# Transformer layer: attention, then a feed-forward block with gated LoRA experts

A Trainium2 kernel in Tile, and a series of changes to it. Each change is traced through the code, then its result is given.

The kernel first records every step as an `Op` in a `Plan`: each operation names the tiles it reads, writes and holds, and it depends on the recorded writers of its reads and readers of its writes. `plan.order()` turns the record into one sequence, and `for o in done: o.fn()` issues the instructions in that sequence under `tc.manual_schedule()`, with the framework adding the semaphores. The loop over `b` interleaves the scores of one batch with the layernorm, transposes and projections of the next. `values`, `attend` and `feed` work on units of two 128-token chunks. The products of `project`, of `values` and of the `wi` and `wo` weights run on float32r high and low halves through `three`; matrix products accumulate in the `"sc"` and `"w"` PSUM tiles, which the scalar and vector engines read out.

## The inputs

The reference program's inputs, by name, type and shape:

~~~text
L0_attn_x: float32 [8, 512, 256]
L0_attn_w_in: float32 [768, 256]
L0_attn_b_in: float32 [768]
L0_attn_w_out: float32 [256, 256]
L0_attn_b_out: float32 [256]
L0_ffn_gate_W: float32 [8, 256]
L0_ffn_gate_b: float32 [8]
L0_ffn_wi_W: float32 [1024, 256]
L0_ffn_wi_b: float32 [1024]
L0_ffn_wo_W: float32 [256, 1024]
L0_ffn_wo_b: float32 [256]
L0_ffn_lora_A: float32 [8, 4, 256]
L0_ffn_lora_B: float32 [8, 1024, 4]
~~~

## The kernel

This version passes the check below. Parts that the changes do not touch are left out, as marked.

~~~python
import heapq
from contextlib import ExitStack
import numpy as np
import concourse.bass as bass
import concourse.tile as tile
from concourse import mybir
from concourse._compat import with_exitstack
from concourse.masks import make_identity
F32 = mybir.dt.float32
F32R = mybir.dt.float32r
AF = mybir.ActivationFunctionType
ALU = mybir.AluOpType
AX = mybir.AxisListType
P = 128
H = 16
HD = 16
NE = 8
R = 4
EPS = 1e-5
SCALE = 0.25
PE, ACT, DVE, POOL, DMA = "PE", "ACT", "DVE", "POOL", "DMA"
class Tile:
    def __init__(self, plan, pool, shape, dtype, tag, bufs, name, inorder):
        self.plan, self.args = plan, (pool, list(shape), dtype, tag, bufs, name)
        self.slot = (id(pool), tag)
        self.order = None
        if inorder:
            self.order = plan.count.get(self.slot, 0)
            plan.count[self.slot] = self.order + 1
        plan.bufs[self.slot] = bufs
        self.real, self.writers, self.readers, self.left, self.end = None, [], [], 0, 0.0
        self.taken = False
    def __call__(self):
        if self.real is None:
            pool, shape, dtype, tag, bufs, name = self.args
            self.real = pool.tile(shape, dtype, tag=tag, bufs=bufs, name=name)
        return self.real
class Op:
    __slots__ = ("eng", "cost", "share", "lag", "fn", "urgency", "tiles", "after", "deps", "ready", "n", "group")
class Plan:
    def __init__(self):
        self.ops, self.count, self.bufs = [], {}, {}
        self.at = 0.0
    def tile(self, pool, shape, dtype, tag, bufs, name, inorder=True):
        return Tile(self, pool, shape, dtype, tag, bufs, name, inorder)
    def op(self, eng, cost, fn, reads=(), writes=(), holds=(), share=1.0, lag=0.0, behind=()):
        o = Op()
        o.eng, o.cost, o.share, o.lag = eng, cost, share, lag
        o.fn, o.n = fn, len(self.ops)
        o.urgency = self.at
        o.group = None
        deps = set(behind)
        for t in reads:
            deps.update(t.writers)
        for t in writes:
            deps.update(t.readers)
        deps.discard(o)
        o.deps, o.after, o.ready = len(deps), [], 0.0
        for d in deps:
            d.after.append(o)
        for t in reads:
            t.readers.append(o)
        for t in writes:
            t.writers.append(o)
        o.tiles = list(dict.fromkeys([*reads, *writes, *holds]))
        for t in o.tiles:
            t.left += 1
        self.ops.append(o)
        return o
    def spread(self, first, base, key):
        ops = self.ops[first:]
        w0, w1 = WIN[key]
        for i, o in enumerate(ops):
            if o.group is None:
                o.group = (key, base, i / len(ops))
                o.urgency = base + w0 + (w1 - w0) * i / len(ops)
    def order(self):
        events, avail = [], {e: [] for e in HOP}
        free = {e: 600.0 for e in HOP}
        live, turn = {}, {}
        done = []
        busy, window, slow = {}, 0, True
        for o in self.ops:
# ... lines 84 to 170 left out
):
    nc = tc.nc
    B, L, D = x.shape
    NC = L // P
    ND = D // P
    F = wi.shape[2]
    NF = F // P
    NG = 2
    NP = 4
    GA = NE + NE * R
    KL = lb.shape[0]
    ER = NE * R
    const = ctx.enter_context(tc.tile_pool(name="const", bufs=1))
    io = ctx.enter_context(tc.tile_pool(name="io", bufs=XB))
    work = ctx.enter_context(tc.tile_pool(name="work", bufs=2))
    unit = ctx.enter_context(tc.tile_pool(name="unit", bufs=2))
    small = ctx.enter_context(tc.tile_pool(name="small", bufs=2))
    ps_s = ctx.enter_context(tc.tile_pool(name="ps_s", bufs=1, space=bass.MemoryType.PSUM))
    ps_w = ctx.enter_context(tc.tile_pool(name="ps_w", bufs=1, space=bass.MemoryType.PSUM))
    plan = Plan()
    def f32(t):
        return t.bitcast(F32)
    def flat(t):
        n = len(t.shape) - 1
        if n == 1:
            return t
        names = "abcdef"[:n]
        return t.rearrange(f"p {' '.join(names)} -> p ({' '.join(names)})")
    def act(n, sbuf=0, small=0):
        return n / 1.2 + (110 if sbuf else 72) + 72 * small
    def dve(n, fast=1.0, small=0):
        return n * 1.0417 * fast + 67 + 60 * small
    def pool(n, two=0):
        return n * (2.08 if two else 0.87) + (175 if two else 140)
    def mm(n, times=1):
        return (max(n / 2.208, 108) + 2.5) * times
    def const_tile(shape, dtype, name, parts=1):
        return plan.tile(const, shape, dtype, name, 1, name)
    def fill(t, value, sel=lambda t: t, eng=POOL, cost=37):
        e = nc.gpsimd if eng == POOL else nc.vector
        plan.op(eng, cost, lambda: e.memset(sel(t()), value), writes=[t])
    xts = {}
    behind = [0.0]
    def landing(size):
        behind[0] = max(0.0, behind[0] + size / DMA_RATE - DMA_COST)
        return DMA_DELAY + size / DMA_RATE + behind[0]
    def load_x(b):
        t = xts[b] = plan.tile(io, [P, NC, D], F32, "xt", XB, f"xt_{b}")
        m = X0 if b == 0 else NC
        for c in range(0, NC, m):
            plan.op(
                DMA, DMA_COST,
                lambda c=c: nc.sync.dma_start(
                    out=t()[:, c : c + m],
                    in_=x[b].rearrange("(p c) d -> p c d", c=NC)[:, c : c + m],
                ),
                writes=[t], lag=landing(m * P * D * 4),
            )
    def load(name, src, shape=None, rows=P, place=None):
        shape = shape or list(src.shape)
        if place is None:
            t = const_tile(shape, F32, name)
        else:
            t = plan.tile(place[0], shape, F32, *place[1:], name)
        plan.op(
            DMA, DMA_COST, lambda: nc.sync.dma_start(out=t()[:rows], in_=src), writes=[t],
            lag=landing(rows * np.prod(src.shape[1:]) * 4),
        )
        return t
    def on_all_partitions(name, src):
        return load(name, src.partition_broadcast(P), [P, src.shape[0]])
    def split(hi, lo, src, pick_hi, pick_lo, pick, n, engs, behind=()):
        e_hi, e_lo = engs
        def high():
            if e_hi == POOL:
                nc.gpsimd.tensor_scalar(pick_hi(), pick(), 1.0, 0.0, ALU.mult, ALU.add)
            elif e_hi == DVE:
                nc.vector.tensor_copy(pick_hi(), pick())
            else:
                nc.scalar.activation(pick_hi(), pick(), AF.Copy)
        def low():
            e = nc.gpsimd if e_lo == POOL else nc.vector
            e.tensor_tensor(pick_lo(), pick(), f32(pick_hi()), ALU.subtract)
        plan.op(
            e_hi, {POOL: pool(n), DVE: dve(n, 0.5), ACT: act(n, 1)}[e_hi], high,
            reads=[src], writes=[hi], holds=[lo], behind=behind,
        )
        plan.op(e_lo, pool(n, 1) if e_lo == POOL else dve(n), low, reads=[src, hi], writes=[lo])
    def fetch(name, src, *places):
        fs = flat(src).rearrange("p (c d) -> p c d", d=D)
        return [
            load(f"{name}_{i}", fs[:, 2 * i : 2 * i + 2], [P, 2, D], place=places[i % len(places)])
            for i in range(fs.shape[1] // 2)
        ]
    def weight(name, shape, parts, engs):
        hi = const_tile(shape, F32R, f"{name}h")
        lo = const_tile(shape, F32R, f"{name}l")
        for i, t in enumerate(parts):
            s = slice(512 * i, 512 * (i + 1))
            split(
                hi, lo, t, lambda s=s: flat(hi())[:, s], lambda s=s: flat(lo())[:, s],
                lambda t=t: flat(t()), 512, engs, [state[0]["stats"]],
            )
        return hi, lo
    ident = const_tile([P, P], F32, "ident")
    plan.op(POOL, 500, lambda: make_identity(nc, ident()), writes=[ident])
    mhalf = const_tile([P, NC], F32, "mhalf")
    fill(mhalf, -0.5)
    rank = const_tile([P, NE], F32, "rank")
    for e in range(NE):
        fill(rank, float(NE - e), lambda t, e=e: t[:, e : e + 1])
    axs_sb = []
    for i in range(2):
        t = const_tile([P, 2 * P], F32R, f"axs{i}")
        fill(t, 1.0, lambda t: f32(t[3 * ER : 4 * ER]), DVE, 274)
        axs_sb.append(t)
    def split_ps(hi, lo, ps, how, pick_hi, pick_lo, n, bias=None, relu=False, name=""):
        func = AF.Relu if relu else AF.Identity
        def kw():
            return {} if bias is None else {"bias": bias()}
        small_ = 0 if bias is None else 1
        if how == "A":
            plan.op(
                ACT, act(n, 0, small_),
                lambda: nc.scalar.activation(pick_hi(), flat(ps()), func, **kw()),
                reads=[ps], writes=[hi], holds=[lo],
            )
            def low():
                src, h = flat(ps()), f32(pick_hi())
                if relu:
                    nc.vector.scalar_tensor_tensor(
                        pick_lo(), src, 0.0, h, ALU.max, ALU.subtract
                    )
                elif bias is None:
                    nc.vector.tensor_tensor(pick_lo(), src, h, ALU.subtract)
                else:
                    nc.vector.scalar_tensor_tensor(
                        pick_lo(), src, bias(), h, ALU.add, ALU.subtract
                    )
            plan.op(DVE, dve(n, 1, small_), low, reads=[ps, hi], writes=[lo])
        else:
            full = plan.tile(work, [P, n], F32, "full", FB, f"full_{name}", False)
            plan.op(
                ACT, act(n, 0, small_),
                lambda: nc.scalar.activation(full(), flat(ps()), func, **kw()),
                reads=[ps], writes=[full], holds=[hi, lo],
            )
            split(
                hi, lo, full, pick_hi, pick_lo, lambda: full(), n,
                ({"B": POOL, "D": DVE, "F": ACT}[how], POOL),
            )
    def layernorm(src, sel, n, pool_, tag, bufs, name, eng=POOL, at_once=None):
        m = at_once or n
        st = plan.tile(small, [P, n, nc.vector.BN_STATS_DIM], F32, "st", 4, f"st_{name}", False)
        mv = plan.tile(small, [P, n, nc.vector.BN_AGGR_DIM], F32, "mv", 4, f"mv_{name}", False)
        for c in range(n):
            plan.op(
                DVE, 335, lambda c=c: nc.vector.bn_stats(st()[:, c, :], sel()[:, c, :]),
                reads=[src], writes=[st],
            )
        for c in range(n):
            plan.op(
                DVE, 75, lambda c=c: nc.vector.bn_aggr(mv()[:, c, :], st()[:, c, :]),
                reads=[st], writes=[mv],
            )
        few = HOW["few"]
        fe = {POOL: nc.gpsimd, DVE: nc.vector}[few]
        nr = plan.tile(small, [P, 2, n], F32, "nr", 4, f"nr_{name}", False)
        plan.op(
            few, 235 if few == POOL else 70,
            lambda: fe.tensor_scalar(nr()[:, 1, :], mv()[:, :, 1], 1.0, EPS, ALU.mult, ALU.add),
            reads=[mv], writes=[nr],
        )
        state[0].setdefault("stats", plan.op(
            POOL, 355 + 165 * n,
            lambda: nc.gpsimd.tensor_tensor(
                nr()[:, 1, :], nr()[:, 1, :], mhalf()[:, :n], ALU.pow
            ),
            reads=[nr, mhalf], writes=[nr],
        ))
        if eng == POOL:
            plan.op(
                few, 235 if few == POOL else 70,
                lambda: fe.tensor_scalar(
                    nr()[:, 0, :], mv()[:, :, 0], -1.0, 0.0, ALU.mult, ALU.add
                ),
                reads=[mv], writes=[nr],
            )
        e = nc.gpsimd if eng == POOL else nc.vector
        dsts = []
        for c0 in range(0, n, m):
            dst = plan.tile(pool_, [P, m, D], F32, tag, bufs, f"ln_{name}_{c0}")
            for c in range(c0, c0 + m):
                def apply(c=c, dst=dst, c0=c0):
                    r = nr()[:, 1, c : c + 1]
                    to, x_ = dst()[:, c - c0, :], sel()[:, c, :]
                    if eng == POOL:
                        e.tensor_scalar(to, x_, nr()[:, 0, c : c + 1], r, ALU.add, ALU.mult)
                    else:
                        e.tensor_scalar(to, x_, mv()[:, c, 0:1], r, ALU.subtract, ALU.mult)
                plan.op(
                    eng, 540 if eng == POOL else 323, apply, reads=[src, nr, mv], writes=[dst]
                )
            dsts.append(dst)
        return dsts
    def transposed(src, n, name, holds):
        ps = plan.tile(ps_w, [P, ND, n * P], F32, "w", PB, f"pst_{name}", False)
        def go():
            for dc in range(ND):
                for c in range(n):
                    nc.tensor.transpose(
                        ps()[:, dc, c * P : (c + 1) * P],
                        src()[:, c, dc * P : (dc + 1) * P],
                        ident(),
                    )
        plan.op(PE, 220 * n, go, reads=[src, ident], writes=[ps], holds=holds)
        return ps
    def three(ps, wh, wl, xh, xl, start=True, stop=True):
        terms = [
            (w, xx)
            for k in range(len(wh))
            for w, xx in ((wh[k], xh[k]), (wh[k], xl[k]), (wl[k], xh[k]))
        ]
        for i, (w, xx) in enumerate(terms):
            nc.tensor.matmul(
                ps, w, xx, start=start and i == 0, stop=stop and i == len(terms) - 1
            )
    state = [{} for _ in range(B)]
    def units(b):
        return (0, 1), (2, 3)
    def prepare(b):
        st = state[b]
        xh = plan.tile(work, [P, ND, L], F32R, "xnh", XNB, f"xnh_{b}")
        xl = plan.tile(work, [P, ND, L], F32R, "xnl", XNB, f"xnl_{b}")
        e = LN0 if b == 0 else POOL
        if LN4 or b == 0 and LN40:
            xns = layernorm(
                xts[b], lambda: xts[b](), NC, work, "xn", XNN, f"x_{b}", e, at_once=2
            )
        else:
            xns = []
        for h in range(2):
            if len(xns) <= h:
                xns += layernorm(
                    xts[b], lambda h=h: xts[b]()[:, 2 * h : 2 * h + 2], 2, work, "xn", XNN,
                    f"x_{b}_{h}", e,
                )
            xn = xns[h]
            ps = transposed(xn, 2, f"xn_{b}_{h}", [xh, xl])
            toks = slice(h * 2 * P, (h + 1) * 2 * P)
            how = HOW["xn"]
            plan.op(
                ACT, act(512),
                lambda ps=ps, toks=toks: nc.scalar.activation(
                    xh()[:, :, toks], ps(), AF.Identity
                ),
                reads=[ps], writes=[xh], holds=[xl],
            )
            plan.op(
                DVE, dve(512),
                lambda ps=ps, toks=toks: nc.vector.tensor_tensor(
                    xl()[:, :, toks], ps(), f32(xh()[:, :, toks]), ALU.subtract
                ),
                reads=[ps, xh], writes=[xl],
            )
        st["x"] = xh, xl
    def project(b, g):
        st = state[b]
        xh, xl = st["x"]
        for t in range(2):
            ps = plan.tile(ps_w, [P, L], F32, "w", PB, f"psqk_{b}_{g}_{t}", False)
            hl = plan.tile(work, [P, 2, L], F32R, "hl", HLB, f"hl_{b}_{g}_{t}")
            for dc in range(ND):
                plan.op(
                    PE, mm(L, 3),
                    lambda ps=ps, dc=dc, t=t: three(
                        ps(), [wqk_h()[:, dc, t, g, :]], [wqk_l()[:, dc, t, g, :]],
                        [xh()[:, dc, :]], [xl()[:, dc, :]], start=dc == 0, stop=dc == ND - 1,
                    ),
                    reads=[xh, xl, wqk_h, wqk_l] + ([ps] if dc else []), writes=[ps], holds=[hl],
                )
            split_ps(
                hl, hl, ps, HOW["qk"] if b else HOW["qk0"],
                lambda hl=hl: hl()[:, 0, :], lambda hl=hl: hl()[:, 1, :], L,
                bias=lambda t=t: bqk_sb()[:, t, g : g + 1], name=f"qk_{b}_{g}_{t}",
            )
            st["hl", g, t] = hl
    def lay_out_k(b, p):
        st = state[b]
        g, j = divmod(p, NP)
        i0 = 2 * HD * j
        hl = st["hl", g, 1]
        rows = plan.tile(work, [P, L], F32R, "rows", RB, f"rows_{b}_{p}")
        for i in range(2):
            plan.op(
                DMA, ROW_COST,
                lambda i=i: nc.sync.dma_start(
                    out=f32(rows()[i::2, :]), in_=f32(hl()[i0 : i0 + 2 * HD])
                ),
# ... lines 470 to 472 left out
    def lay_out_q(b, p, cs):
# ... lines 474 to 478 left out
        if two_by_two(b, cs):
            q = plan.tile(unit, [P, 2, n], F32R, "x1", X1B, f"q_{b}_{p}")
            for i in range(2):
                def go(i=i, i0=2 * HD * j):
                    part = f32(hl()[i0 : i0 + 2 * HD])[:, i : i + 1, toks]
                    nc.sync.dma_start(
                        out=f32(q()[i::2, 0]), in_=part.to_broadcast([2 * HD, 2, n])
                    )
# ... lines 487 to 491 left out
        for e in range(2):
            for i in range(2):
                def go(e=e, i=i, i0=HD * (2 * j + e)):
                    part = f32(hl()[i0 : i0 + HD])[:, i : i + 1, toks]
                    nc.sync.dma_start(
                        out=f32(q()[64 * e + i : 64 * e + 64 : 2, e, :n]),
                        in_=part.to_broadcast([HD, 2, n]),
                    )
                plan.op(DMA, ROW_COST, go, reads=[hl], writes=[q], lag=Q_DELAY)
        st["q", p, cs] = q
    def two_by_two(b, cs):
        return BOTH and b == 0 and 0 in cs
    def scores(b, cs, p, t0):
# ... lines 505 to 507 left out
        for c in range(len(cs)):
            u, i = divmod(cs[c], 2)
            if p == 0 and i == 0:
                st["esum", u] = plan.tile(work, [P, 2, H], F32, "esum", 4, f"esum_{b}_{u}")
            esum = st["esum", u]
            cols = slice(c * P, (c + 1) * P)
            now = t0 + c
            def at(what, e=0):
                plan.ops[-1].group = (what, now + e / 2, 0.0)
                plan.ops[-1].urgency = now + e / 2 - PRI[what]
            scs = []
            for e in range(2):
                scs.append(plan.tile(ps_s, [P, L], F32, "sc", SB, f"sc_{b}_{p}_{cs[c]}_{e}"))
                def product(sc=scs[e], q=q, k=k, cols=cols, e=e):
                    nc.tensor.matmul(sc(), q()[:, e, cols], k(), start=True, stop=True)
                if not both:
                    plan.op(PE, SC_COST, product, reads=[q, k], writes=[scs[e]])
                    at("mm", e)
            if both:
                def products(scs=scs, q=q, k=k, cols=cols):
                    for e, sc in enumerate(scs):
                        rows = slice(64 * e, 64 * (e + 1))
                        nc.tensor.matmul(
                            sc(), q()[rows, 0, cols], k()[rows], start=True, stop=True
                        )
                plan.op(PE, BOTH_COST, products, reads=[q, k], writes=scs, share=0.5)
                at("mm")
            for e, sc in enumerate(scs):
                nmax = plan.tile(small, [P, 1], F32, "nmax", 8, f"nmax_{b}_{p}_{cs[c]}_{e}")
# ... lines 537 to 553 left out
    def quick(b, u):
        soon = (b, u) in QUICK
        return (END, DVE) if soon else (HOW, POOL)
    def values(b, u):
# ... lines 558 to 563 left out
        v = st["v", u] = plan.tile(unit, [P, ND, n * P], F32, "v", VB, f"v_{name}")
        psv = plan.tile(ps_w, [P, ND, n * P], F32, "w", PB, f"psv_{name}", False)
        for m in range(ND):
            def product(m=m, rows=slice(m * P, (m + 1) * P)):
                three(
                    psv()[:, m, :],
                    [wv_h()[:, dc, rows] for dc in range(ND)],
                    [wv_l()[:, dc, rows] for dc in range(ND)],
                    [sxh()[:, dc, cols] for dc in range(ND)],
                    [sxl()[:, dc, cols] for dc in range(ND)],
                )
# ... lines 575 to 586 left out
    def attend(b, u):
# ... lines 588 to 594 left out
        asum = plan.tile(small, [P, n, H], F32, "asum", 2, f"asum_{name}")
# ... lines 596 to 606 left out
        wide = plan.tile(unit, [P, n, D], F32, "wide", 1, f"wide_{name}")
# ... lines 608 to 617 left out
        o = plan.tile(work, [P, n * D], F32, "full", FB, f"o_{name}", False)
        oh = plan.tile(unit, [P, ND, n * P], F32R, "oh", OB, f"oh_{name}")
        ol = plan.tile(unit, [P, ND, n * P], F32R, "ol", OB, f"ol_{name}")
# ... lines 621 to 629 left out
        y = plan.tile(unit, [P, n, D], F32, "y", 1, f"y_{name}")
        psy = plan.tile(ps_w, [P, n, D], F32, "w", PB, f"psy_{name}", False)
# ... lines 632 to 659 left out
        xh = plan.tile(unit, [P, ND, n * P], F32R, "x2h", X2B, f"x2h_{name}")
        xl = plan.tile(unit, [P, ND, n * P], F32R, "x2l", X2B, f"x2l_{name}")
# ... lines 662 to 666 left out
        psga = plan.tile(ps_w, [P, 4 * P], F32, "w", PB, f"psg_{name}", False)
        def psg():
            t = psga()[:, : 2 * n * GA]
            return t.rearrange("p (t c m) -> p t c m", t=2, c=n)
        def gate():
            for c in range(n):
                cols = slice(c * P, (c + 1) * P)
                for dc in range(ND):
                    nc.tensor.matmul(
                        psg()[:, :, c], xh()[:, dc, cols], wga_hl()[:, dc], start=dc == 0, stop=False
                    )
                    nc.tensor.matmul(
                        psg()[:, 0, c], xl()[:, dc, cols], wga_hl()[:, dc, 0],
                        start=False, stop=dc == ND - 1,
                    )
        gated = plan.op(PE, 444 * n, gate, reads=[xh, xl, wga_hl], writes=[psga])
        ga = plan.tile(small, [P, n, NE], F32, "ga", 2, f"ga_{name}")
        best = plan.tile(small, [P, n], F32, "best", 2, f"best_{name}")
        first = plan.tile(small, [P, n], F32, "first", 2, f"first_{name}")
        pick = plan.tile(small, [P, 2, n, NE], F32, "pick", 2, f"pick_{name}")
        ax2 = plan.tile(small, [P, 2, n, ER], F32, "ax2", 2, f"ax2_{name}")
        ax = plan.tile(small, [P, n, ER], F32, "ax", 2, f"ax_{name}")
        ax3 = plan.tile(small, [P, n, 3, ER], F32R, "ax3", 2, f"ax3_{name}")
        def part(t, *c):
            return psg()[(slice(None), t, *(c or (slice(None),)), slice(NE))]
        plan.op(
# ... lines 693 to 751 left out
        else:
            plan.op(
                DVE, 135,
                lambda: nc.vector.tensor_copy(
                    ax3()[:, :, :2], ax().unsqueeze(2).to_broadcast([P, n, 2, ER])
                ),
                reads=[ax], writes=[ax3],
            )
        ae = nc.gpsimd if HOW["ax"] == POOL else nc.vector
        plan.op(
            HOW["ax"], 283 if HOW["ax"] == POOL else 135,
# ... lines 763 to 765 left out
        def turned():
            for c in range(n):
                nc.tensor.transpose(
                    psga()[: 3 * ER, (4 - n + c) * P : (5 - n + c) * P],
                    f32(ax3()[:, c]).rearrange("p t m -> p (t m)"), ident(),
                )
        plan.op(PE, 110 * n, turned, reads=[ax3, ident], writes=[psga])
        axs = axs_sb[u % 2]
        plan.op(
            ACT, act(n * P),
            lambda: nc.scalar.activation(axs()[: 3 * ER, : n * P], psga()[: 3 * ER, (4 - n) * P :], AF.Copy),
            reads=[psga], writes=[axs],
        )
        st["fed", u] = xh, xl, gated, axs, x1
    def feed(b, u):
        st = state[b]
        cs = units(b)[u]
        n = len(cs)
        name = f"{b}_{cs[0]}"
        how, eng = quick(b, u)
        ve = nc.vector if eng == DVE else nc.gpsimd
        xh, xl, gated, axs, x1 = st["fed", u]
        hh, hl = [], []
        for f2 in range(NF // 2):
            ps = plan.tile(ps_w, [P, 2, n * P], F32, "w", PB, f"psh_{name}_{f2}", False)
            a = plan.tile(work, [P, 2, n * P], F32R, "hTh", HB, f"hTh_{name}_{f2}")
            c = plan.tile(work, [P, 2, n * P], F32R, "hTl", HB, f"hTl_{name}_{f2}")
            for i in range(2):
                def go(ps=ps, i=i, f2=f2):
                    fs = slice((2 * f2 + i) * P, (2 * f2 + i + 1) * P)
                    three(
                        ps()[:, i, :],
                        [wi_h()[:, dc, fs] for dc in range(ND)],
                        [wi_l()[:, dc, fs] for dc in range(ND)],
                        [xh()[:, dc, :] for dc in range(ND)],
                        [xl()[:, dc, :] for dc in range(ND)],
                        start=i == 0, stop=False,
                    )
                plan.op(
                    PE, mm(n * P, 6), go,
                    reads=[xh, xl, wi_h, wi_l] + ([ps] if i else []), writes=[ps],
                    holds=[a, c], behind=[gated],
                )
            def experts(ps=ps, f2=f2):
                for i in range(2):
                    fs = slice((2 * f2 + i) * P, (2 * f2 + i + 1) * P)
                    nc.tensor.matmul(
                        ps()[:, i, :], lbs()[:KL, fs], axs()[:KL, : n * P],
                        start=False, stop=i == 1,
                    )
            plan.op(PE, mm(n * P, 2), experts, reads=[ps, lbs, axs], writes=[ps])
            split_ps(
                a, c, ps, how["h"][f2], lambda a=a: flat(a()), lambda c=c: flat(c()), n * D,
                relu=True, name=f"h_{name}_{f2}",
            )
            hh.append(a)
            hl.append(c)
        z = plan.tile(unit, [P, n, D], F32, "z", 1, f"z_{name}")
        psz = plan.tile(ps_w, [P, n, D], F32, "w", PB, f"psz_{name}", False)
        for i in range(n):
            cols = slice(i * P, (i + 1) * P)
            for f2 in range(NF // 2):
                plan.op(
                    PE, mm(D, 6),
                    lambda i=i, f2=f2, cols=cols: three(
                        psz()[:, i, :],
                        [hh[f2]()[:, k, cols] for k in range(2)],
                        [hl[f2]()[:, k, cols] for k in range(2)],
                        [wo_h()[:, 2 * f2 + k, :] for k in range(2)],
                        [wo_l()[:, 2 * f2 + k, :] for k in range(2)],
                        start=(f2 == 0), stop=(f2 == NF // 2 - 1),
                    ),
                    reads=[hh[f2], hl[f2], wo_h, wo_l] + ([psz] if i or f2 else []),
                    writes=[psz], holds=[z],
                )
        plan.op(
            DVE, dve(n * D),
            lambda: nc.vector.tensor_tensor(
                z(), psz(), wob_sb().unsqueeze(1).to_broadcast([P, n, D]), ALU.add
            ),
            reads=[psz, wob_sb], writes=[z],
        )
        (res,) = layernorm(z, lambda: z(), n, unit, "res", RSB, f"z_{name}", eng)
        plan.op(
            eng, pool(n * D, 1) if eng == POOL else dve(n * D),
            lambda: ve.tensor_tensor(res(), x1(), res(), ALU.add),
            reads=[x1, res], writes=[res],
        )
        plan.op(
            DMA, DMA_COST,
            lambda: nc.sync.dma_start(
                out=out[b].rearrange("(p c) d -> p c d", c=NC)[:, cs[0] : cs[0] + n],
                in_=res(),
            ),
            reads=[res], lag=DMA_DELAY,
        )
    NPR = H // 2
    STEPS = 2 * NPR
    def during(base, key, what, *args):
        first = len(plan.ops)
        r = what(*args)
        plan.spread(first, base, key)
        return r
    ones = const_tile([P, P], F32R, "ones")
    def warm_up():
        fill(ones, 1.0, f32, DVE, 135)
        ps = plan.tile(ps_s, [P, L], F32, "sc", SB, "psu")
        def go():
            rhs = ones().unsqueeze(1).to_broadcast([P, 2, P])
            nc.tensor.matmul(ps()[:, : 2 * P], ones(), rhs, start=True, stop=True)
        for i in range(WARM):
            plan.op(PE, mm(2 * P), go, reads=[ones], writes=[ps])
    q_rows = [const_tile([P, 2, QW * P], F32R, f"q{i}") for i in range(QB)]
    turn = [0]
    def blank():
        for q in q_rows:
            fill(q, 0.0, lambda t: f32(t[64:, 0]), POOL, 290)
            fill(q, 0.0, lambda t: f32(t[:64, 1]), POOL, 290)
    def fetch_first():
        parts = [
            load(f"wqk_{dc}", wqk[:, dc], [P, 2, NG, P], place=(work, "full", FB))
            for dc in range(ND)
        ]
        return load("bqk", bqk), parts
    during(-9000, "first", load_x, 0)
    wqk_in = during(-8990, "first", fetch_first)
    during(5000, "warm", warm_up)
    during(0, "blank", blank)
    def first_weights():
        bq, parts = wqk_in
        h = const_tile([P, ND, 2, NG, P], F32R, "wqkh")
        lo = const_tile([P, ND, 2, NG, P], F32R, "wqkl")
        for dc in range(ND):
            t = parts[dc]
# ... lines 900 to 933 left out
    def gate_weights():
# ... lines 935 to 950 left out
        for f0 in range(0, F, 512):
            fs = slice(f0, f0 + 512)
            hi = plan.tile(work, [P, 512], F32R, "full", FB, f"lbh_{f0}", False)
# ... lines 954 to 965 left out
            )
        return hl, gate_b, s
    wga_hl, gb_sb, lbs = during(0, "gate", gate_weights)
    wi_h, wi_l = during(0, "wi", weight, "wi", wi.shape, wi_in, (POOL, POOL))
    wo_h, wo_l = during(0, "wo", weight, "wo", wo.shape, wo_in, (POOL, POOL))
    wob_sb = during(0, "consts", on_all_partitions, "wob", wob)
    for b in range(B):
        t = 2 * STEPS * b
        if b + 2 < B:
            behind[0] = 0.0
            during(t, "load", load_x, b + 2)
        apart = units(b) if b in APART else [(0, 1, 2, 3)]
        for i, cs in enumerate(apart):
            for p in range(NPR):
                at = t + STEPS * i + p * len(cs)
                during(at if b or i else at - 6000, "q" if b or i else "q0", lay_out_q, b, p, cs)
                scores(b, cs, p, at)
        if b + 1 < B:
            during(t, "prepare", prepare, b + 1)
            for g in range(NG):
                during(t, f"project{g}", project, b + 1, g)
                for p in range(NP * g, NP * (g + 1)):
                    n = 2 if b + 1 in APART else 4
                    during(t + n * p, "k", lay_out_k, b + 1, p)
        for u in range(len(units(b))):
            tu = t + STEPS * (u if b in APART else 1)
            left = 2 * B - 1 - (2 * b + u)
            k = f"_{left}" if left < 3 else f"_first{u}" if b == 0 else f"{u}"
            during(tu, "v" + (k if b == 0 else ""), values, b, u)
            during(tu, "attend" + k, attend, b, u)
            during(tu, "feed" + k, feed, b, u)
    done = plan.order()
    with tc.manual_schedule():
        for o in done:
            o.fn()
WIN = {'first': (0.0, 1.0),
 'warm': (0.0, 1.0),
 'blank': (1754.62, 428.97),
 'wqk0': (0.0, 1.0),
 'loads': (-3247.57, -1785.07),
 'prepare0': (0.0, 1.0),
 'project00': (0.0, 1.0),
 'k0': (869.83, 872.2),
 'project01': (-80.96, 797.7),
 'x1': (-1690.74, -453.95),
 'wv': (1410.34, 1443.08),
 'consts': (1359.24, 1797.98),
# ... lines 1013 to 1040 left out
PRI = {'mm': 2715.94,
 'max': -1972.8,
 'exp': -301.43}
HOW = {'few': 'POOL',
# ... lines 1045 to 1051 left out
END = {'o': 'E', 'x2': 'A', 'h': 'ABAA'}
QUICK = (0, 0), (7, 1)
HOP = {
    PE: {PE: 0.0, None: 197.0},
    ACT: {POOL: 175.0, None: 152.0},
    DVE: {POOL: 155.0, None: 127.0},
    POOL: {POOL: 96.0, None: 70.0},
    DMA: {None: 70.0},
}
DMA_COST = 440.0
DMA_RATE = 260.0
ROW_COST = 635.0
Q_DELAY = 2150.0
K_DELAY = 2750.0
SC_COST = 240.0
BOTH_COST = 450.0
BOTH = True
APART = 0, 1, 2, 3, 4, 5, 6, 7
QW = 2
CLOCK = 3413.0
IDLE = 0.42
DMA_DELAY = 1700.0
X0 = 2
LN0 = 'DVE'
LN4 = True
LN40 = True
XNN = 2
W0LO = 'DVE'
WARM = 100
XB = 4
HLB = 6
RB = 8
QB = 6
FB = 2
HB = 4
SB = 5
PB = 3
XNB = 2
VB = 2
OB = 1
X1B = 3
X2B = 2
RSB = 1
def _k_major(w):
    n, k = w.shape
    return w.T.reshape(k // P, P, n).transpose(1, 0, 2)
def _laid_out(L0_attn_x, L0_attn_w_in, L0_attn_b_in, L0_attn_w_out, L0_attn_b_out,
              L0_ffn_gate_W, L0_ffn_gate_b, L0_ffn_wi_W, L0_ffn_wi_b, L0_ffn_wo_W, L0_ffn_wo_b,
              L0_ffn_lora_A, L0_ffn_lora_B):
    D = L0_attn_x.shape[-1]
    F = L0_ffn_wi_W.shape[0]
    w_in = L0_attn_w_in.reshape(H, 3, HD, D)
    b_in = L0_attn_b_in.reshape(H, 3, HD)
    wqk = w_in[:, :2].swapaxes(0, 1)
    bqk = b_in[:, :2].swapaxes(0, 1).reshape(2, 2, P)
    lb = L0_ffn_lora_B.transpose(0, 2, 1).reshape(-1, F)
    low = np.zeros((3 * NE * R + 2, 1), np.float32)
# ... lines 1109 to 1126 left out
def kernel(**inputs):
# ... lines 1128 to 1131 left out
    for name, a in _laid_out(**{k: np.asarray(v) for k, v in inputs.items()}).items():
        a = np.ascontiguousarray(a)
        arrays[f"in_{name}"] = a
        args.append(
            nc.dram_tensor(
# ... lines 1137 to 1139 left out
    args.append(
        nc.dram_tensor("out", arrays["in_x"].shape, F32, kind="ExternalOutput").ap()
# ... lines 1142 to 1146 left out
~~~

## The check

Each version is built for the chip and then run in the instruction-level simulator with its race detector on. The run must end, and the outputs must be finite and agree with the reference within bounds. A version can fail by a data race (a PSUM bank conflict among them), a semaphore race, a deadlock, NaN or inf, wrong values, a read of memory that it has not written, or a refusal by the build. The simulator fills memory that was never written with NaN and refuses most reads of bytes that still belong to an earlier tile. Tile gives a tile its slot at its first write; tiles of one tag take their slots in the order in which the code first writes them, while other ready work may be reordered; a deadlock over slots is found when the kernel is built.

## Change 1, to the kernel above

~~~diff
--- before.py
+++ after.py
@@ -319,7 +319,7 @@
                 hi, lo, full, pick_hi, pick_lo, lambda: full(), n,
                 ({"B": POOL, "D": DVE, "F": ACT}[how], POOL),
             )
-    def layernorm(src, sel, n, pool_, tag, bufs, name, eng=POOL, at_once=None):
+    def layernorm(src, sel, n, pool_, tag, bufs, name, eng=POOL, at_once=None, into=None):
         m = at_once or n
         st = plan.tile(small, [P, n, nc.vector.BN_STATS_DIM], F32, "st", 4, f"st_{name}", False)
         mv = plan.tile(small, [P, n, nc.vector.BN_AGGR_DIM], F32, "mv", 4, f"mv_{name}", False)
@@ -359,9 +359,9 @@
         e = nc.gpsimd if eng == POOL else nc.vector
         dsts = []
         for c0 in range(0, n, m):
-            dst = plan.tile(pool_, [P, m, D], F32, tag, bufs, f"ln_{name}_{c0}")
+            dst, at = into or (plan.tile(pool_, [P, m, D], F32, tag, bufs, f"ln_{name}_{c0}"), 0)
             for c in range(c0, c0 + m):
-                def apply(c=c, dst=dst, c0=c0):
+                def apply(c=c, dst=dst, c0=c0 - at):
                     r = nr()[:, 1, c : c + 1]
                     to, x_ = dst()[:, c - c0, :], sel()[:, c, :]
                     if eng == POOL:
@@ -777,6 +777,8 @@
             reads=[psga], writes=[axs],
         )
         st["fed", u] = xh, xl, gated, axs, x1
+        if b == B - 1 and u == len(units(b)) - 1:
+            keep_on(o)
     def feed(b, u):
         st = state[b]
         cs = units(b)[u]
@@ -875,6 +877,15 @@
             nc.tensor.matmul(ps()[:, : 2 * P], ones(), rhs, start=True, stop=True)
         for i in range(WARM):
             plan.op(PE, mm(2 * P), go, reads=[ones], writes=[ps])
+    def keep_on(o):
+        first = len(plan.ops)
+        for i in range(LATE):
+            ps = plan.tile(ps_w, [P, 2 * P], F32, "w", PB, f"psl_{i}", False)
+            def go(ps=ps):
+                rhs = ones().unsqueeze(1).to_broadcast([P, 2, P])
+                nc.tensor.matmul(ps(), ones(), rhs, start=True, stop=True)
+            plan.op(PE, mm(2 * P), go, reads=[ones, o], writes=[ps])
+        plan.spread(first, 1e9, "warm")
     q_rows = [const_tile([P, 2, QW * P], F32R, f"q{i}") for i in range(QB)]
     turn = [0]
     def blank():
@@ -1077,6 +1088,7 @@
 LN40 = True
 XNN = 2
 W0LO = 'DVE'
+LATE = 24
 WARM = 100
 XB = 4
 HLB = 6
~~~

The change gives `layernorm` an optional `into` destination and has `attend`, for the last unit, call a new `keep_on`, which plans 24 matmuls on `ones` into `psl_` tiles that nothing reads. Two things are to be checked: whether the `psl_` tiles can take and give back the `PB` slots of `"w"` without a deadlock, and whether naming `o` as a read leaves its `"full"` slot free in time for later tiles.

`keep_on` makes `LATE` = 24 tiles of tag `"w"`, which has `PB` = 3 slots. One operation names each: `plan.op(PE, mm(2 * P), go, reads=[ones, o], writes=[ps])`, so its `left` is 1, and `plan.bufs` enters it under the same key as the other `"w"` tiles. It depends on the writers of `ones` and `o` only, and nothing reads `ps`. A `psl_` tile gives its slot back with the matmul that takes it, so it needs no second `"w"` tile and supplies none. Its 256 fp32 columns fit one bank of its own, so `start=True` clears no other group's bits; the Trainium skill's PSUM page limits that clearing to the bank written.

`o` has tag `"full"` with `FB` = 2. The reads add 24 to `o.left`, but no `psl_` operation waits for a later `"full"` tile, and those can pass through the second slot one after another. In the issued code `go` touches only `ps()` and `ones()`, so `o` is free after its real accesses. `layernorm` without `into` still gets `at` = 0.

Verdict: it passes the check.

Result: the version passed the check.

## Change 2, to the kernel above

This one passes the check and is taken as given; a later change starts from it.

~~~diff
--- before.py
+++ after.py
@@ -36,7 +36,7 @@
             self.real = pool.tile(shape, dtype, tag=tag, bufs=bufs, name=name)
         return self.real
 class Op:
-    __slots__ = ("eng", "cost", "share", "lag", "fn", "urgency", "tiles", "after", "deps", "ready", "n", "group")
+    __slots__ = ("eng", "cost", "share", "lag", "fn", "urgency", "tiles", "after", "deps", "ready", "n", "group", "mark")
 class Plan:
     def __init__(self):
         self.ops, self.count, self.bufs = [], {}, {}
@@ -47,6 +47,7 @@
         o = Op()
         o.eng, o.cost, o.share, o.lag = eng, cost, share, lag
         o.fn, o.n = fn, len(self.ops)
+        o.mark = writes[0].args[-1] if writes else None
         o.urgency = self.at
         o.group = None
         deps = set(behind)
@@ -274,6 +275,7 @@
         return hi, lo
     ident = const_tile([P, P], F32, "ident")
     plan.op(POOL, 500, lambda: make_identity(nc, ident()), writes=[ident])
+    calm_sb = const_tile([P, 1], F32, "calm")
     mhalf = const_tile([P, NC], F32, "mhalf")
     fill(mhalf, -0.5)
     rank = const_tile([P, NE], F32, "rank")
@@ -434,6 +436,7 @@
                 reads=[ps, xh], writes=[xl],
             )
         st["x"] = xh, xl
+        st["xn"] = xns[-1]
     def project(b, g):
         st = state[b]
         xh, xl = st["x"]
@@ -994,7 +997,58 @@
             during(tu, "v" + (k if b == 0 else ""), values, b, u)
             during(tu, "attend" + k, attend, b, u)
             during(tu, "feed" + k, feed, b, u)
-    done = plan.order()
+    def settle(done):
+        def of(eng, *marks):
+            return [o for mark in marks for o in done if o.eng == eng and o.mark == mark]
+        def behind(last, ops):
+            for o in ops:
+                done.remove(o)
+            i = done.index(last) + 1
+            done[i:i] = ops
+        behind(of(DVE, "ln_x_0_2")[-1], of(DVE, "bqk"))
+        lbh = of(DVE, "lbh_0", "lbh_512")
+        behind(of(DVE, "xnl_0")[-1], lbh)
+        st2, turns = of(DVE, "st_x_2"), of(DVE, "hl_0_0_0", "hl_0_0_1", "hl_0_1_0")
+        st1, maxes = of(DVE, "st_x_1"), of(DVE, "nmax_0_0_1_1", "nmax_0_2_0_1")
+        behind(turns[0], st1[:2])
+        behind(turns[1], st1[2:] + of(DVE, "mv_x_1"))
+        behind(turns[2], st2[:2])
+        behind(maxes[0], st2[2:] + of(DVE, "mv_x_2"))
+        behind(of(DVE, "nmax_0_2_0_1")[0], of(DVE, "st_x_3", "mv_x_3"))
+        lbs = of(DVE, "lbs")
+        behind(of(DVE, "nmax_0_1_1_1")[0], lbs[:1])
+        behind(of(DVE, "nmax_0_3_0_1")[0], lbs[1:])
+        behind(of(DVE, "nmax_0_4_1_1")[0], of(DVE, "wga"))
+        nr = [[o for o in done if o.eng == POOL and o.mark == f"nr_x_{i}"] for i in range(4)]
+        wih, wil = of(POOL, "wih"), of(POOL, "wil")
+        woh, wol = of(POOL, "woh"), of(POOL, "wol")
+        behind(of(DVE, "mv_x_1")[-1], nr[1] + [wih[2], wil[2], wih[3], wil[3]])
+        behind(of(DVE, "mv_x_2")[-1], nr[2])
+        behind(of(POOL, "ln_x_2_2")[-1], nr[3])
+        behind(
+            [o for o in of(POOL, "ln_x_3_0")][-1], [woh[0], wol[0], woh[1], wol[1]]
+        )
+        behind(of(POOL, "hl_1_0_0")[-1], [woh[2], wol[2], woh[3], wol[3]])
+        calm = Op()
+        calm.eng, calm.mark = POOL, None
+        calm.fn = lambda: nc.gpsimd.tensor_scalar(
+            calm_sb(), state[0]["xn"]()[:, 1, :1], 1.0, 0.0, ALU.mult, ALU.add
+        )
+        last = of(DVE, "ln_x_0_2")[-1]
+        early = [o for o in done[done.index(nr[0][-1]) + 1 : done.index(last)] if o.eng == POOL]
+        behind(last, early)
+        done.insert(done.index(last) + 1, calm)
+        rows = []
+        for p in range(NP):
+            if p < X1B:
+                rows += of(DMA, f"q_0_{p}")
+            rows += of(DMA, f"rows_0_{p}")
+            if p == 1:
+                rows += of(DMA, "wo_0", "wo_1", "wo_2", "wo_3")
+        behind(turns[1], rows)
+        extra = of(PE, "psu")[FIRST:]
+        return [o for o in done if o not in extra]
+    done = settle(plan.order())
     with tc.manual_schedule():
         for o in done:
             o.fn()
@@ -1077,6 +1131,7 @@
 LN40 = True
 XNN = 2
 W0LO = 'DVE'
+FIRST = 30
 WARM = 100
 XB = 4
 HLB = 6
~~~

## Change 3, on top of change 2

This one passes the check and is taken as given; a later change starts from it.

~~~diff
--- before.py
+++ after.py
@@ -1009,11 +1009,10 @@
         lbh = of(DVE, "lbh_0", "lbh_512")
         behind(of(DVE, "xnl_0")[-1], lbh)
         st2, turns = of(DVE, "st_x_2"), of(DVE, "hl_0_0_0", "hl_0_0_1", "hl_0_1_0")
-        st1, maxes = of(DVE, "st_x_1"), of(DVE, "nmax_0_0_1_1", "nmax_0_2_0_1")
-        behind(turns[0], st1[:2])
-        behind(turns[1], st1[2:] + of(DVE, "mv_x_1"))
-        behind(turns[2], st2[:2])
-        behind(maxes[0], st2[2:] + of(DVE, "mv_x_2"))
+        behind(lbh[-1], of(DVE, "st_x_1"))
+        behind(turns[0], of(DVE, "mv_x_1") + st2[:1])
+        behind(turns[1], st2[1:3])
+        behind(turns[2], st2[3:] + of(DVE, "mv_x_2"))
         behind(of(DVE, "nmax_0_2_0_1")[0], of(DVE, "st_x_3", "mv_x_3"))
         lbs = of(DVE, "lbs")
         behind(of(DVE, "nmax_0_1_1_1")[0], lbs[:1])
@@ -1046,7 +1045,8 @@
             if p == 1:
                 rows += of(DMA, "wo_0", "wo_1", "wo_2", "wo_3")
         behind(turns[1], rows)
-        extra = of(PE, "psu")[FIRST:]
+        i = done.index([o for o in done if o.eng == PE and o.mark == "pst_xn_0_0"][0])
+        extra = [o for o in done[i:] if o.eng == PE and o.mark == "psu"][6:]
         return [o for o in done if o not in extra]
     done = settle(plan.order())
     with tc.manual_schedule():
@@ -1131,7 +1131,6 @@
 LN40 = True
 XNN = 2
 W0LO = 'DVE'
-FIRST = 30
 WARM = 100
 XB = 4
 HLB = 6
~~~

## Change 4, on top of change 1

~~~diff
--- before.py
+++ after.py
@@ -822,45 +822,57 @@
             )
             hh.append(a)
             hl.append(c)
+        last = b == B - 1 and u == len(units(b)) - 1
         z = plan.tile(unit, [P, n, D], F32, "z", 1, f"z_{name}")
-        psz = plan.tile(ps_w, [P, n, D], F32, "w", PB, f"psz_{name}", False)
-        for i in range(n):
-            cols = slice(i * P, (i + 1) * P)
-            for f2 in range(NF // 2):
-                plan.op(
-                    PE, mm(D, 6),
-                    lambda i=i, f2=f2, cols=cols: three(
-                        psz()[:, i, :],
-                        [hh[f2]()[:, k, cols] for k in range(2)],
-                        [hl[f2]()[:, k, cols] for k in range(2)],
-                        [wo_h()[:, 2 * f2 + k, :] for k in range(2)],
-                        [wo_l()[:, 2 * f2 + k, :] for k in range(2)],
-                        start=(f2 == 0), stop=(f2 == NF // 2 - 1),
-                    ),
-                    reads=[hh[f2], hl[f2], wo_h, wo_l] + ([psz] if i or f2 else []),
-                    writes=[psz], holds=[z],
-                )
-        plan.op(
-            DVE, dve(n * D),
-            lambda: nc.vector.tensor_tensor(
-                z(), psz(), wob_sb().unsqueeze(1).to_broadcast([P, n, D]), ALU.add
-            ),
-            reads=[psz, wob_sb], writes=[z],
-        )
-        (res,) = layernorm(z, lambda: z(), n, unit, "res", RSB, f"z_{name}", eng)
-        plan.op(
-            eng, pool(n * D, 1) if eng == POOL else dve(n * D),
-            lambda: ve.tensor_tensor(res(), x1(), res(), ALU.add),
-            reads=[x1, res], writes=[res],
-        )
-        plan.op(
-            DMA, DMA_COST,
-            lambda: nc.sync.dma_start(
-                out=out[b].rearrange("(p c) d -> p c d", c=NC)[:, cs[0] : cs[0] + n],
-                in_=res(),
-            ),
-            reads=[res], lag=DMA_DELAY,
-        )
+        res = plan.tile(unit, [P, n, D], F32, "res", RSB, f"res_{name}") if last else None
+        for some in [[i] for i in range(n)] if last else [list(range(n))]:
+            m, i0 = len(some), some[0]
+            sel = slice(i0, i0 + m)
+            part = f"z_{name}_{i0}" if last else f"z_{name}"
+            psz = plan.tile(ps_w, [P, m, D], F32, "w", PB, f"ps{part}", False)
+            for i in some:
+                cols = slice(i * P, (i + 1) * P)
+                for f2 in range(NF // 2):
+                    plan.op(
+                        PE, mm(D, 6),
+                        lambda i=i, i0=i0, f2=f2, cols=cols, psz=psz: three(
+                            psz()[:, i - i0, :],
+                            [hh[f2]()[:, k, cols] for k in range(2)],
+                            [hl[f2]()[:, k, cols] for k in range(2)],
+                            [wo_h()[:, 2 * f2 + k, :] for k in range(2)],
+                            [wo_l()[:, 2 * f2 + k, :] for k in range(2)],
+                            start=(f2 == 0), stop=(f2 == NF // 2 - 1),
+                        ),
+                        reads=[hh[f2], hl[f2], wo_h, wo_l] + ([psz] if i > i0 or f2 else []),
+                        writes=[psz], holds=[z],
+                    )
+            plan.op(
+                DVE, dve(m * D),
+                lambda sel=sel, m=m, psz=psz: nc.vector.tensor_tensor(
+                    z()[:, sel], psz(), wob_sb().unsqueeze(1).to_broadcast([P, m, D]), ALU.add
+                ),
+                reads=[psz, wob_sb], writes=[z],
+            )
+            r = layernorm(
+                z, lambda sel=sel: z()[:, sel], m, unit, "res", RSB, part, eng,
+                into=(res, i0) if last else None,
+            )
+            r = r[0]
+            plan.op(
+                eng, pool(m * D, 1) if eng == POOL else dve(m * D),
+                lambda sel=sel, r=r: ve.tensor_tensor(
+                    r()[:, sel], x1()[:, sel], r()[:, sel], ALU.add
+                ),
+                reads=[x1, r], writes=[r],
+            )
+            plan.op(
+                DMA, DMA_COST,
+                lambda sel=sel, r=r, c0=cs[0] + i0, m=m: nc.sync.dma_start(
+                    out=out[b].rearrange("(p c) d -> p c d", c=NC)[:, c0 : c0 + m],
+                    in_=r()[:, sel],
+                ),
+                reads=[r], lag=DMA_DELAY,
+            )
     NPR = H // 2
     STEPS = 2 * NPR
     def during(base, key, what, *args):
~~~

The change splits the last unit's output stage into one pass per chunk, each with its own `psz` tile, layernorm, addition and store, sharing `z` and `res`. Two things are to be checked: whether `apply`, through `into=(res, i0)`, fills exactly the column of `res` that the addition and store then use, and whether the separate `psz` tiles get `"w"` slots beside the `psl_` tiles without a deadlock.

For the last unit `some` is `[0]`, then `[1]`, so `m` = 1 and `sel` = `slice(i0, i0 + 1)`. `layernorm` runs with `n` = 1 and `into=(res, i0)`: `c` = 0 and `c0=c0 - at` = `-i0`, so `dst()[:, c - c0, :]` is column `i0` of `res`, filled from `z()[:, sel]`. The addition and the store use `r()[:, sel]`, the same column, and the store goes to chunk `cs[0] + i0`. Loop values are bound as defaults. Column 1 is applied after column 0's store, because `deps.update(t.readers)` covers `res`. Other units get one pass with `i0` = 0, as many columns as before.

`"w"` has `PB` = 3 slots. Two `psz` tiles can hold two while they wait for `hh` and `hl`. The third passes the unit's `psh_` tiles, which need `xh`, `xl`, the weights, `axs` and `split_ps`, and `psl_` tiles, which need `ones` and `o`; none needs a `psz`. The second `z` write also waits for the first layernorm, which uses no PSUM. Both additions are reached and return their slots.

Verdict: it passes the check.

Result: the version passed the check.

## Change 5, on top of change 3

~~~diff
--- before.py
+++ after.py
@@ -1033,10 +1033,7 @@
         calm.fn = lambda: nc.gpsimd.tensor_scalar(
             calm_sb(), state[0]["xn"]()[:, 1, :1], 1.0, 0.0, ALU.mult, ALU.add
         )
-        last = of(DVE, "ln_x_0_2")[-1]
-        early = [o for o in done[done.index(nr[0][-1]) + 1 : done.index(last)] if o.eng == POOL]
-        behind(last, early)
-        done.insert(done.index(last) + 1, calm)
+        done.insert(done.index(nr[0][-1]) + 1, calm)
         rows = []
         for p in range(NP):
             if p < X1B:
~~~

The change stops moving the `early` Pool operations behind the last `ln_x_0_2` operation and inserts `calm` directly after the last `nr_x_0` operation. Two things are to be checked: whether the Pool operations left at their planned places still follow the moved operations whose results they read, and whether the column of `state[0]["xn"]` that `calm` reads has been written by that point.

`settle` still puts `nr[1]` directly behind the last `mv_x_1` operation and `nr[2]` behind the last `mv_x_2` operation. The deleted lines moved only the Pool operations lying between `nr[0][-1]` and the last `ln_x_0_2` operation. So these two groups still follow the statistics they read.

`state[0]["xn"]` is `xns[-1]`. With `LN40 = True`, `prepare(0)` calls `layernorm` with `at_once=2`, so that tile is `ln_x_0_2`, holding chunks 2 and 3, and `calm` reads its column 1, chunk 3. Its writer is `apply` with `c` = 3 on the vector engine, planned with `reads=[src, nr, mv]`. It therefore depends on both writers of `nr_x_0`, the `few` operation and the `ALU.pow` one, and the latter is `nr[0][-1]`. Both `apply` operations of `ln_x_0_2` stand after it in `done`. `done.insert(done.index(nr[0][-1]) + 1, calm)` puts `calm` ahead of them, and `o.fn()` is called in that order, so `calm` reads `ln_x_0_2` with no write before it. Nothing reads `calm_sb`, so no output depends on the value read; the simulator's rule on unwritten memory is what breaks.

Verdict: it reads memory that it has not written, or goes out of bounds.

Result: the version read memory that it had not written, or went out of bounds.

~~~text
RuntimeError: Attempt to read data for sbuf tensor ln_x_0_2_194 (id: 36) accessed memory that's uninitialized
~~~
